# A change to a kernel

A Trainium2 kernel in raw Bass. Each change is traced through the code before it is run; then its result is given, and at the end why.

## The kernel

This version passes the check below. Parts that the changes do not touch are left out, as marked.

~~~python
from contextlib import ExitStack
import concourse.bass as bass
from concourse import mybir
F32 = mybir.dt.float32
BF16 = mybir.dt.bfloat16
I32 = mybir.dt.int32
ALU = mybir.AluOpType
ACT = mybir.ActivationFunctionType
P = 128
TILES = 4
GROUP = TILES * P
PAIR_TILES = 2 * TILES
PAIR = 2 * GROUP
LN_EPS = 1e-5
NO_ROW = 1 << 20
X, T, X1, XS, XD, ET, NORM_COLS = 0, 8, 16, 24, 28, 32, 36
def landed(i, ring=1, dmas=1):
    return 16 * dmas * (i // ring + 1)
def build(nc, x, edge_attr_T, src_cols, dst_cols, next_cols, dst_rows, prev_rows,
          bias_columns, free_rows, msg_W1, msg_W2, upd_W1, upd_W2, W1a, W1b, W2a, W2b, out):
    n_nodes, D = x.shape
# ... lines 22 to 28 stand in the diff
    row_map = nc.dram_tensor("row_map_scratch", [P * MAP_COLS, 1], I32, kind="Internal").ap()
    same_d = nc.dram_tensor("same_scratch", [EG, GROUP], F32, kind="Internal").ap()
    rcount_d = nc.dram_tensor("rcount_scratch", [EG, GROUP], F32, kind="Internal").ap()
    counts_d = nc.dram_tensor("counts_scratch", [2, EG, GROUP], BF16, kind="Internal").ap()
    ctx = ExitStack()
    with ctx:
        def sb(name, shape, dt=F32):
            return ctx.enter_context(nc.sbuf_tensor(name, shape, dt))
        def sem(name):
            return ctx.enter_context(nc.semaphore(name))
# ... lines 39 to 43 left out
        eps, first_root = sb("eps", [P, 1]), sb("first_root", [P, 1])
# ... lines 45 to 50 left out
        upd_W2s = sb("upd_W2s", [P, 1, P])
        W1as = sb("W1as", [P, 2, 2 * P])
        W1bs = sb("W1bs", [P, 2, P])
        W2as = sb("W2as", [P, 3, 2 * P])
        W2bs = sb("W2bs", [P, 2, P])
        cols = sb("cols", [P, 9])
        MSG_B1, MSG_B2, UPD_B1, B1A, B1B, B2A, GLOB = 0, 1, 2, 3, 5, 6, 8
        b2a_full = sb("b2a_full", [P, 2])
# ... lines 59 to 79 left out
        room = [sb(f"room{k}", [P, PAIR]) for k in range(27)]
# ... lines 81 to 83 left out
        n_x, n_x1 = take(4), take(4)
        n_xn, n_t, n_x1n, n_out = take(2), take(2), take(2), take(2)
        n_hT, n_uT, n_h1T, n_v0T, n_v1T = take(2), take(2), take(2), take(2), take(2)
        a_sdT = take(1)[0]
        a_room = [sb(f"a_room{k}", [P, GROUP]) for k in range(17)]
        a_xs, a_xd, a_xdn, a_attrT, a_sum, a_new = (
            a_room[0:2], a_room[2:6], a_room[6:8], a_room[8:10], a_room[10:12], a_room[12:14])
        a_xsn, a_mT, a_uT = a_room[14:17]
        a_t, a_same = sb("a_t", [P, GROUP]), sb("a_same", [P, GROUP])
        def row_room(k, dt=F32):
            return sb(f"row{k}", [EG, GROUP], dt)[:, :]
        half = [room[k // 2][:, (k % 2) * GROUP:(k % 2 + 1) * GROUP] for k in range(54)]
        v_half = 2 * room.index(n_v0T[0])
        o_half = 2 * room.index(n_out[0])
        samer, count, through, count2, ones_r, zeros_r = (half[v_half + k][0:EG, :] for k in range(6))
# ... lines 99 to 112 stand in the diff
                    return [sb(f"{name}_{what}{k}", [P, n, *shape]) for k in range(2)]
                self.stats = two("stats", 6)
                self.both, self.diff, self.sq = two("both"), two("diff"), two("sq")
                self.mean, self.sumsq, self.sd, self.rstd, self.shift = (
                    two("mean"), two("sumsq"), two("sd"), two("rstd"), two("shift"))
        an, bn = Norms("an", NORM_COLS), Norms("bn", 8)
        psT, psU, psV, psD = (ctx.enter_context(nc.psum_tensor(f"ps{k}", [P, PAIR], F32)) for k in "TUVD")
        psV_lo, psV_hi = psV[:, 0:GROUP], psV[:, GROUP:PAIR]
        cols_in, free_in, second_w_in = map(sem, ("cols_in", "free_in", "second_w_in"))
# ... lines 122 to 124 left out
        L = sems("lists", "idx same scan ends carry carry_col count rcount same_out counts_out rcount_out map_out")
        W = sems("folded", "pe dve rows_in")
        bias_in, bias_chain, bias_rows_in = map(sem, ("bias_in", "bias_chain", "bias_rows_in"))
        S = sems("batch", "stats link var sd norms")
        N = sems("n", "xn hb hT_ps hT u_ps uT d_ps t z zb x1n h1T_ps h1T v0_ps v1_ps v0T v1T o_ps out")
        n_x_in, n_x1_in, n_x1_stored = (slot_sems(f"n_{w}", 4) for w in ("x_in", "x1_in", "x1_stored"))
        n_out_stored = slot_sems("n_out_stored", 2)
        A = sems("a", "hb xsn xdn sd_ps sdT m_ps mT sum u_ps uT o_ps t z zb new")
        a_xs_in, a_attr_in, a_stored = (slot_sems(f"a_{w}", 2) for w in ("xs_in", "attr_in", "stored"))
        a_xd_in = slot_sems("a_xd_in", 4)
        a_same_in, a_counts_in = sem("a_same_in"), sem("a_counts_in")
        map_set, map_got = slot_sems("map_set", 4), slot_sems("map_got", 4)
        B = sems("b", "stats link var sd norms xsn xdn s_ps d_ps sT dT m_ps mT z_ps zT sum agg u_ps uT o_ps xb new")
        b_src_in, b_scattered, b_xd_in = (slot_sems(f"b_{w}", 4) for w in ("src_in", "scattered", "xd_in"))
        b_attr_in, b_same_in = slot_sems("b_attr_in", 2), slot_sems("b_same_in", 2)
        FIRST, END = -4, max(NP + 5, 2 * EG + 5)
        LAST_BATCH = max(NP + 1, 2 * EG + 1)
        B_FIRST, B_END = -4, EG + 3
# ... lines 143 to 154 stand in the diff
            return 0 <= e < EG
        def node_rows(t, p):
            first = min(p * PAIR, n_nodes - PAIR)
            return t[first:first + PAIR, :].rearrange("(p j) f -> p (j f)", p=P)
        def edge_rows(t, e):
            return t[e * GROUP:(e + 1) * GROUP, :].rearrange("(j p) f -> p j f", p=P)
        def tiles(t):
            return t[:, :].rearrange("p (j f) -> p j f", f=P)
        def tile(t, j):
            return t[:, j * P:(j + 1) * P]
        def list_row(t, e):
            return t[e:e + 1, :].broadcast_to([P, GROUP])
        block = ctx.enter_context(nc.Block())
        @block.sync
        def _(sp):
            def load_x(p):
# ... lines 171 to 176 stand in the diff
            sp.dma_start(nextc[:, :, :], next_cols).then_inc(next_in, 16)
            sp.dma_start(dstr, dst_rows).then_inc(rows_in, 16)
# ... lines 179 to 181 left out
            for s in range(FIRST, END):
# ... lines 183 to 220 left out
                if s % 2 == 0 and edge(e) and e > 0 or s == 1:
                    if edge(e - 1):
                        sp.wait_ge(A["u_ps"], e - 1 + 1)
                    for part in range(2):
                        sp.dma_start(a_counts[3 * part:3 * part + 3, :],
                                     counts_d[part][e:e + 1, :].broadcast_to([3, GROUP])).then_inc(a_counts_in, 16)
                p = s - 2
                if pair(p):
                    sp.wait_ge(n_x1_in[p % 4], landed(p, 4))
# ... lines 230 to 235 stand in the diff
                    if p == NP - 1:
# ... lines 237 to 266 stand in the diff
            def transposes(ps, src, n):
                for j in range(n):
                    last = pe.transpose(tile(ps, j), tile(src, j), ident[:, :])
                return last
            def product(ps, weights, h, parts):
                for k, (row, part) in enumerate(parts):
                    last = pe.matmul(ps, weights[:, row, h * P:(h + 1) * P], part,
                                     start=(k == 0), stop=(k == len(parts) - 1))
                return last
            def pair_product(ps, weights, row, h, src):
                for half_ in range(2):
                    part = slice(half_ * GROUP, (half_ + 1) * GROUP)
                    last = product(ps[:, part], weights, h, [(row, src[:, part])])
                return last
            def rows_product(ps, parts, weights, first, n):
                for j in range(first, first + n):
                    for h, part in enumerate(parts):
                        last = pe.matmul(tile(ps, j), tile(part, j), weights[:, h, :], start=(h == 0),
                                         stop=(h == len(parts) - 1))
                return last
# ... lines 287 to 306 left out
            def fold_second():
# ... lines 308 to 310 left out
                pe.matmul(psV[0:1, 896:1024], cols[:, MSG_B2:MSG_B2 + 1], upd_W1s[:, 1, :], start=True, stop=True
                          ).then_inc(W["pe"], 1)
# ... lines 313 to 318 stand in the diff
                even = s % 2 == 0
                p = s + 1
                if pair(p):
                    pe.wait_ge(N["xn"], p + 1)
                    if pair(p - 4):
# ... lines 324 to 330 stand in the diff
                    rows_product(psV, [a_uT], upd_W2s, 0, TILES).then_inc(A["o_ps"], 1)
                e = k
                if not even and edge(e):
                    pe.wait_ge(A["sdT"], e + 1)
                    pe.wait_ge(a_attr_in[e % 2], landed(e, 2))
                    if pair(s - 3):
                        pe.wait_ge(N["v1T"], s - 3 + 1)
# ... lines 338 to 354 left out
                if pair(p):
# ... lines 356 to 360 left out
                    pair_product(psU, upd_W1s, 0, 0, n_hT[p % 2]).then_inc(N["u_ps"], 1)
                if s == -1:
                    fold_first()
                p = s - 2
                if pair(p):
# ... lines 366 to 371 stand in the diff
                    pe.wait_ge(A["xsn"], e + 1)
                    if pair(s + 1):
                        pe.wait_ge(N["uT"], s + 1 + 1)
                    if pair(s - 3):
                        pe.wait_ge(N["v0T"], s - 3 + 1)
# ... lines 377 to 390 left out
                if pair(p):
                    pe.wait_ge(N["uT"], p + 1)
                    if pair(p - 4):
                        pe.wait_ge(N["out"], p - 4 + 1)
                    rows_product(psD, [n_uT[p % 2]], upd_W2s, 0, PAIR_TILES).then_inc(N["d_ps"], 1)
                if s == -1:
                    fold_second()
# ... lines 398 to 451 stand in the diff
                if bias is None:
                    return act.activation(out_, in_, ACT.Relu)
                return act.activation(out_, in_, ACT.Relu, bias=bias)
            def col(k):
                return cols[:, k:k + 1]
            def norm(b, first, n, dst, src, func=ACT.Relu):
                r = b % 2
                for j in range(n):
                    c = first + j
                    last = act.activation(tile(dst, j), tile(src, j), func,
                                          bias=an.shift[r][:, c:c + 1], scale=an.rstd[r][:, c:c + 1])
# ... lines 463 to 469 left out
            act.activation(first_root[:, :], eps[:, :], ACT.Sqrt, bias=eps[:, :], scale=1.0 / D)
            weights(msg_W1s, msg_W1, edge_w_in)
            weights(msg_W2s, msg_W2, edge_w_in)
            weights(W2as, W2a, last_w_in)
# ... lines 474 to 479 stand in the diff
                               ).then_inc(S["sd"], 1)
            for s in range(FIRST, END):
                k = s // 2
                even = s % 2 == 0
                p = s + 1
                if pair(p):
                    act.wait_ge(S["norms"], p - 2 + 3)
# ... lines 487 to 492 stand in the diff
                        act.wait_ge(b2a_ready, 1)
                        act.wait_ge(L["same_out"], 16)
# ... lines 495 to 497 left out
                    if pair(p - 2):
                        act.wait_ge(N["o_ps"], 2 * (p - 2 + 1))
# ... lines 500 to 506 stand in the diff
                    act.wait_ge(S["norms"], 2 * e - 1 + 3)
                    if edge(e - 1):
                        act.wait_ge(A["sd_ps"], e - 1 + 1)
                    norm(2 * e - 1, XS, TILES, a_xsn, a_xs[e % 2]).then_inc(A["xsn"], 1)
                if not even and edge(e):
                    act.wait_ge(A["m_ps"], e + 1)
# ... lines 513 to 547 left out
                if even and edge(e):
                    act.wait_ge(A["sd_ps"], e + 1)
                    if edge(e - 1):
                        act.wait_ge(A["u_ps"], e - 1 + 1)
                    relu(a_sdT[:, :], psU[:, :]).then_inc(A["sdT"], 1)
                if not even and edge(e):
                    act.wait_ge(A["u_ps"], e + 1)
                    if edge(e - 1):
                        act.wait_ge(A["o_ps"], e - 1 + 1)
# ... lines 557 to 601 stand in the diff
                for j in range(n):
                    last = dve.bn_stats(norms.stats[b % 2][:, first + j, :], tile(src, j))
                return last
            def variances(norms, r, link, n):
                st = norms.stats[r]
                dve.tensor_tensor(norms.diff[r][:, :], st[:, :, 1], st[:, :, 4], ALU.subtract).then_inc(link, 1)
                dve.tensor_tensor(norms.both[r][:, :], st[:, :, 2], st[:, :, 5], ALU.add)
                dve.wait_ge(link, 3 * n - 2)
                dve.scalar_tensor_tensor(out=norms.sq[r][:, :], in0=norms.diff[r][:, :], scalar=D / 4.0,
                                         in1=norms.diff[r][:, :], op0=ALU.mult, op1=ALU.mult).then_inc(link, 1)
                dve.scalar_tensor_tensor(out=norms.mean[r][:, :], in0=norms.diff[r][:, :], scalar=-0.5, in1=st[:, :, 1],
                                         op0=ALU.mult, op1=ALU.add)
                dve.wait_ge(link, 3 * n - 1)
                return dve.tensor_tensor(norms.sumsq[r][:, :], norms.sq[r][:, :], norms.both[r][:, :], ALU.add)
            def invert(norms, r, link, n):
                dve.reciprocal(norms.rstd[r][:, :], norms.sd[r][:, :]).then_inc(link, 1)
                dve.wait_ge(link, 3 * n)
                return dve.scalar_tensor_tensor(out=norms.shift[r][:, :], in0=norms.mean[r][:, :], scalar=-1.0,
                                                in1=norms.rstd[r][:, :], op0=ALU.mult, op1=ALU.mult)
            def affine(b, first, n, t, dst, z, z_done, zb):
                r = b % 2
                for j in range(n):
                    c = first + j
                    last = dve.scalar_tensor_tensor(out=tile(t, j), in0=tile(t, j), scalar=an.mean[r][:, c:c + 1],
                                                    in1=gamma_b, op0=ALU.subtract, op1=ALU.mult)
                    if j % TILES == TILES - 1:
                        last.then_inc(z, 1)
                for j in range(n):
                    c = first + j
                    if j % TILES == 0:
                        dve.wait_ge(z, z_done - (n - 1 - j) // TILES)
# ... lines 633 to 638 stand in the diff
                dve.memset(zeros_r, 0.0).then_inc(const_ready, 1)
                dve.wait_ge(lists_in, 32)
# ... lines 641 to 649 left out
                dve.tensor_tensor_scan(count, samer, ones_r, 0.0, ALU.mult, ALU.add).then_inc(L["scan"], 1)
                dve.tensor_tensor_scan(through, samer, zeros_r, 1.0, ALU.mult, ALU.add).then_inc(L["scan"], 1)
# ... lines 652 to 691 left out
            for r in range(2):
                last = dve.memset(an.stats[r][:, :, :], 0.0)
            dve.memset(one[:, :], 1.0)
            dve.memset(ones3[:, :], 1.0)
            dve.memset(eps[:, :], LN_EPS).then_inc(const_ready, 1)
            dve.wait_ge(const_ready, 1)
            last = None
# ... lines 699 to 704 stand in the diff
                        dve.wait_ge(free_in, 16)
                    dve.wait_ge(S["norms"], p + 3)
                    if pair(p - 4):
                        dve.wait_ge(n_x1_stored[p % 4], landed(p - 4, 4))
# ... lines 709 to 731 stand in the diff
                        dve.wait_ge(n_out_stored[p % 2], landed(p - 2, 2))
                    for half_ in range(2):
                        dve.wait_ge(N["o_ps"], 2 * p + half_ + 1)
                        part = slice(half_ * GROUP, (half_ + 1) * GROUP)
                        last_out = dve.tensor_tensor(n_out[p % 2][:, part], psD[:, part], n_x1[p % 4][:, part], ALU.add)
                    last_out.then_inc(N["out"], 1)
                e = k + 1
                if not even and edge(e):
                    dve.wait_ge(a_xs_in[e % 2], landed(e, 2, TILES))
                    stats(an, s, XS, TILES, a_xs[e % 2])
# ... lines 742 to 750 stand in the diff
                    dve.wait_ge(N["hb"], p + 1)
                    dve.tensor_tensor(n_t[p % 2][:, :], n_xn[p % 2][:, :], psD[:, :], ALU.add).then_inc(N["t"], 1)
# ... lines 753 to 762 stand in the diff
                if s == -1:
                    lists_second()
                p = s + 3
                if pair(p) and p != 1:
                    dve.wait_ge(n_x_in[p % 4], landed(p, 4))
                    last = stats(an, s + 1, X, PAIR_TILES, n_x[p % 4])
                if -2 <= s <= LAST_BATCH:
# ... lines 770 to 774 left out
                    if s >= 0 and not even and edge((s - 1) // 2):
                        dve.wait_ge(A["xdn"], (s - 1) // 2 + 1)
                    invert(an, s % 2, S["link"], s + 3).then_inc(S["norms"], 1)
                if s == -2:
                    lists_first()
# ... lines 780 to 789 stand in the diff
                    bias_split()
# ... lines 791 to 838 stand in the diff
            pool.wait_ge(ident_ready, 1)
            pool.affine_select(out=ident[:, :], in_=ident[:, :], compare_op=ALU.not_equal, fill=1.0, base=0,
                               pattern=[[-1, P]], channel_multiplier=1).then_inc(ident_ready, 1)
            def gather(dst, table, idx, semaphore):
                pool.indirect_dma_start(out=dst, out_offset=None, in_=table,
                                        in_offset=bass.IndirectOffsetOnAxis(ap=idx, axis=0)).then_inc(semaphore, 16)
            def scatter(table, idx, src, semaphore):
                pool.indirect_dma_start(out=table, in_=src, in_offset=None,
                                        out_offset=bass.IndirectOffsetOnAxis(ap=idx, axis=0),
                                        bounds_check=n_nodes - 1, oob_is_err=False).then_inc(semaphore, 16)
            def add_in(dst, src, semaphore):
# ... lines 850 to 855 stand in the diff
                even = s % 2 == 0
                if s == FIRST:
# ... lines 858 to 864 stand in the diff
                    if p == 0:
                        pool.wait_ge(free_in, 16)
                    pool.wait_ge(N["hT_ps"], p + 1)
                    add_row(n_xn[p % 2], upd_b2_b, PAIR_TILES).then_inc(N["hb"], 1)
                e = k
                if not even and edge(e):
# ... lines 871 to 883 stand in the diff
                        pool.wait_ge(A["new"], e - 4 + 1)
                    for j in range(TILES):
                        gather(tile(a_xd[e % 4], j), x, dstc[:, e, j:j + 1], a_xd_in[e % 4])
                e = k + 1
                if even and edge(e):
# ... lines 889 to 906 left out
                if edge(g):
                    if g == 0:
                        all_landed(pool, map_set, EG, TILES)
# ... lines 910 to 917 stand in the diff
                    if edge(g - 4):
                        pool.wait_ge(B["xsn"], g - 4 + 1)
                    for j in range(TILES):
                        gather(tile(b_xs[g % 4], j), x1_table, src_row[:, g, j:j + 1], b_src_in[g % 4])
                g = i + 1
                if edge(g):
                    pool.wait_ge(b_xd_in[g % 4], landed(g, 4))
                    if edge(g - 4):
                        pool.wait_ge(B["new"], g - 4 + 1)
                    pool.tensor_tensor(tiles(b_xb[g % 4]), tiles(b_xd[g % 4]), b2b_b.unsqueeze(1).broadcast_to([P, TILES, P]),
# ... lines 928 to 933 stand in the diff
def kernel(**inputs):
# ... lines 935 to 945 left out
    dst, none = a["dst"], np.full(1, -1, a["dst"].dtype)
# ... lines 947 to 969 left out
~~~

## The check

Each version is built for the chip and then run in the instruction-level simulator with its race detector on. The run must end, and the outputs must be finite and agree with the reference within bounds. A version can fail by a data race, a semaphore race, a deadlock, NaN or inf, wrong values, a read of memory that it has not written, or a refusal by the build. The simulator fills memory that was never written with NaN and refuses most reads of bytes that still belong to an earlier tile.

## Change 1, to the kernel above

~~~diff
--- before.py
+++ after.py
@@ -22,7 +22,7 @@
     NP = -(-n_nodes // PAIR)
     EG = src_cols.shape[1]
     n_edges = EG * GROUP
-    assert D == P and NP > 12 and EG >= 8
+    assert D == P and NP > 12 and NP == 2 * EG
     x1_table = nc.dram_tensor("x1_scratch", [n_nodes + n_edges, D], F32, kind="Internal").ap()
     x1, x1_edge = x1_table[0:n_nodes, :], x1_table[n_nodes:n_nodes + n_edges, :]
     MAP_COLS = -(-n_nodes // P)
@@ -99,14 +99,17 @@
         rcount = row_room("_rcount")
         dstr, prevr = (row_room(k, I32) for k in ("_dst", "_prev"))
         counts_hi, counts_lo = (sb(w, [EG, GROUP], BF16)[:, :] for w in ("counts_hi", "counts_lo"))
-        b_taken = [0]
-        def take_half(n):
-            b_taken[0] += n
-            return half[b_taken[0] - n:b_taken[0]]
-        b_xs, b_xd, b_xb, b_new = take_half(4), take_half(4), take_half(4), take_half(4)
-        b_xsn, b_xdn, b_attrT, b_sT, b_dT = take_half(2), take_half(2), take_half(2), take_half(2), take_half(2)
-        b_mT, b_uT = [take_half(2), take_half(2)], [take_half(2), take_half(2)]
-        b_zT, b_sum, b_agg, b_same, b_rcount = take_half(2), take_half(2), take_half(2), take_half(2), take_half(2)
+        def halves_of(rooms):
+            return [half[2 * room.index(r) + k] for r in rooms for k in range(2)]
+        def whole(ts):
+            return [t[:, :] for t in ts]
+        b_xs, b_xd = halves_of(n_x[0:2]), halves_of(n_x[2:4])
+        b_xsn, b_xdn, b_attrT, b_sT = (halves_of([r]) for r in (n_xn[0], n_xn[1], n_t[0], n_t[1]))
+        b_dT, b_zT = halves_of([n_hT[0]]), halves_of([n_hT[1]])
+        b_mT = [halves_of([n_uT[h]]) for h in range(2)]
+        b_same, b_rcount, b_xb, b_sum, b_agg = map(whole, (a_xs, a_attrT, a_xd, a_xdn, a_sum))
+        b_uT = [halves_of([n_v0T[h]]) for h in range(2)]
+        b_new = halves_of(n_x1[0:2])
         class Norms:
             def __init__(self, name, n):
                 def two(what, *shape):
@@ -143,12 +146,10 @@
         def all_landed(eng, slots, n, dmas=1):
             for k, s in enumerate(slots):
                 eng.wait_ge(s, 16 * dmas * len(range(k, n, len(slots))))
-        def first_phase_done(eng):
-            eng.wait_ge(N["out"], NP)
-            eng.wait_ge(A["new"], EG)
-            all_landed(eng, n_x1_stored, NP)
-            all_landed(eng, n_out_stored, NP)
-            all_landed(eng, a_stored, EG)
+        LAST = EG - 1
+        TAIL = NP
+        def t_batch(e):
+            return 2 * e + 3 - (e == LAST)
         def pair(p):
             return 0 <= p < NP
         def edge(e):
@@ -171,6 +172,29 @@
                 if pair(p - 4):
                     sp.wait_ge(N["xn"], p - 4 + 1)
                 sp.dma_start(n_x[p % 4][:, :], node_rows(x, p)).then_inc(n_x_in[p % 4], 16)
+            def store_x1_edge(e):
+                sp.wait_ge(A["new"], e + 1)
+                sp.dma_start(edge_rows(x1_edge, e), tiles(a_new[e % 2])).then_inc(a_stored[e % 2], 16)
+            def second_loads(i):
+                g = i + 3
+                if edge(g):
+                    if edge(g - 4):
+                        sp.wait_ge(B["xb"], g - 4 + 1)
+                        sp.wait_ge(B["xdn"], g - 4 + 1)
+                    sp.wait_ge(a_stored[g % 2], landed(g, 2))
+                    sp.dma_start(tiles(b_xd[g % 4]), edge_rows(x1_edge, g)).then_inc(b_xd_in[g % 4], 16)
+                g = i + 1
+                if edge(g):
+                    if edge(g - 2):
+                        sp.wait_ge(B["m_ps"], g - 2 + 1)
+                    sp.dma_start(b_attrT[g % 2][:, :], edge_attr_T[:, g * GROUP:(g + 1) * GROUP]
+                                 ).then_inc(b_attr_in[g % 2], 16)
+                g = i
+                if edge(g):
+                    if edge(g - 2):
+                        sp.wait_ge(B["agg"], g - 2 + 1)
+                    sp.dma_start(b_same[g % 2][:, :], list_row(same_d, g)).then_inc(b_same_in[g % 2], 16)
+                    sp.dma_start(b_rcount[g % 2][:, :], list_row(rcount_d, g)).then_inc(b_same_in[g % 2], 16)
             load_x(0)
             sp.dma_start(dstc[:, :, :], dst_cols).then_inc(lists_in, 16)
             sp.dma_start(srcc[:, :, :], src_cols).then_inc(lists_in, 16)
@@ -230,6 +254,17 @@
                     if p == NP - 1:
                         sp.wait_ge(n_x1_stored[(p - 1) % 4], landed(p - 1, 4))
                     sp.dma_start(node_rows(x1, p), n_x1[p % 4][:, :]).then_inc(n_x1_stored[p % 4], 16)
+                if s == TAIL + 1:
+                    store_x1_edge(LAST - 1)
+                if s == TAIL + 2:
+                    store_x1_edge(LAST)
+                    sp.wait_ge(L["rcount_out"], 16)
+                    sp.wait_ge(N["xn"], NP)
+                    sp.wait_ge(N["zb"], NP)
+                    sp.wait_ge(A["xdn"], EG)
+                    sp.wait_ge(A["m_ps"], EG)
+                    for i in range(B_FIRST, 1):
+                        second_loads(i)
                 p = s - 5
                 if pair(p):
                     sp.wait_ge(N["out"], p + 1)
@@ -237,30 +272,10 @@
                         sp.wait_ge(n_out_stored[(p - 1) % 2], landed(p - 1, 2))
                     sp.dma_start(node_rows(out, p), n_out[p % 2][:, :]).then_inc(n_out_stored[p % 2], 16)
                 e = k - 3
-                if s % 2 == 0 and edge(e):
-                    sp.wait_ge(A["new"], e + 1)
-                    sp.dma_start(edge_rows(x1_edge, e), tiles(a_new[e % 2])).then_inc(a_stored[e % 2], 16)
-            sp.wait_ge(L["rcount_out"], 16)
-            first_phase_done(sp)
-            for i in range(B_FIRST, B_END):
-                g = i + 3
-                if edge(g):
-                    if edge(g - 4):
-                        sp.wait_ge(B["xb"], g - 4 + 1)
-                        sp.wait_ge(B["xdn"], g - 4 + 1)
-                    sp.dma_start(tiles(b_xd[g % 4]), edge_rows(x1_edge, g)).then_inc(b_xd_in[g % 4], 16)
-                g = i + 1
-                if edge(g):
-                    if edge(g - 2):
-                        sp.wait_ge(B["m_ps"], g - 2 + 1)
-                    sp.dma_start(b_attrT[g % 2][:, :], edge_attr_T[:, g * GROUP:(g + 1) * GROUP]
-                                 ).then_inc(b_attr_in[g % 2], 16)
-                g = i
-                if edge(g):
-                    if edge(g - 2):
-                        sp.wait_ge(B["agg"], g - 2 + 1)
-                    sp.dma_start(b_same[g % 2][:, :], list_row(same_d, g)).then_inc(b_same_in[g % 2], 16)
-                    sp.dma_start(b_rcount[g % 2][:, :], list_row(rcount_d, g)).then_inc(b_same_in[g % 2], 16)
+                if s % 2 == 0 and edge(e) and e < LAST - 1:
+                    store_x1_edge(e)
+            for i in range(1, B_END):
+                second_loads(i)
             all_landed(sp, b_scattered, EG, TILES)
         @block.tensor
         def _(pe):
@@ -313,6 +328,42 @@
                 pe.wait_ge(L["carry"], 2)
                 pe.matmul(psV[0:EG, 2 * EG:2 * EG + 1], carries[:, 0:EG], one[:, :], start=True, stop=True
                           ).then_inc(L["carry_col"], 1)
+            ta_ps, tb_ps, z_ps, d_ps = psT[:, 0:GROUP], psT[:, GROUP:PAIR], psU[:, 0:GROUP], psU[:, GROUP:PAIR]
+            m_ps, u_ps = (psV_lo, psV_hi), (psD[:, 0:GROUP], psD[:, GROUP:PAIR])
+            def second(i):
+                g = i
+                if edge(g):
+                    r = g % 2
+                    pe.wait_ge(B["sT"], g + 1)
+                    pe.wait_ge(b_attr_in[r], landed(g, 2))
+                    product(m_ps[0], W1as, 0, [(0, b_sT[r]), (1, b_attrT[r])])
+                    product(m_ps[1], W1as, 1, [(0, b_sT[r]), (1, b_attrT[r])]).then_inc(B["m_ps"], 1)
+                g = i - 1
+                if edge(g):
+                    r = g % 2
+                    pe.wait_ge(B["dT"], g + 1)
+                    pe.wait_ge(B["agg"], g + 1)
+                    product(u_ps[0], W2as, 0, [(0, b_dT[r]), (1, b_agg[r])])
+                    product(u_ps[1], W2as, 1, [(0, b_dT[r]), (1, b_agg[r])]).then_inc(B["u_ps"], 1)
+                g = i
+                if edge(g):
+                    r = g % 2
+                    pe.wait_ge(B["mT"], g + 1)
+                    product(z_ps, W1bs, 0, [(0, b_mT[0][r]), (1, b_mT[1][r])]).then_inc(B["z_ps"], 1)
+                g = i + 1
+                if edge(g):
+                    r = g % 2
+                    pe.wait_ge(B["xsn"], g + 1)
+                    transposes(ta_ps, b_xsn[r], TILES).then_inc(B["s_ps"], 1)
+                    pe.wait_ge(B["xdn"], g + 1)
+                    transposes(tb_ps, b_xdn[r], TILES).then_inc(B["d_ps"], 1)
+                g = i - 1
+                if edge(g):
+                    r = g % 2
+                    if edge(g - 1):
+                        pe.wait_ge(B["new"], g - 1 + 1)
+                    pe.wait_ge(B["uT"], g + 1)
+                    rows_product(d_ps, [b_uT[0][r], b_uT[1][r]], W2bs, 0, TILES).then_inc(B["o_ps"], 1)
             pe.wait_ge(ident_ready, 2)
             for s in range(FIRST, END):
                 k = s // 2
@@ -324,7 +375,7 @@
                         pe.wait_ge(N["h1T"], p - 4 + 1)
                     transposes(psT, n_xn[p % 2], PAIR_TILES).then_inc(N["hT_ps"], 1)
                 e = k - 1
-                if even and edge(e):
+                if even and edge(e) and e < LAST:
                     pe.wait_ge(A["uT"], e + 1)
                     if pair(s - 3):
                         pe.wait_ge(N["v1T"], s - 3 + 1)
@@ -366,6 +417,8 @@
                     pe.wait_ge(N["x1n"], p + 1)
                     if pair(p + 3):
                         pe.wait_ge(N["hT"], p + 3 + 1)
+                    if s == TAIL:
+                        pe.wait_ge(A["t"], EG)
                     transposes(psT, n_x1n[p % 2], PAIR_TILES).then_inc(N["h1T_ps"], 1)
                 e = k
                 if even and edge(e):
@@ -398,54 +451,27 @@
                 p = s - 2
                 if pair(p):
                     pe.wait_ge(N["h1T"], p + 1)
-                    if even and edge(k - 1):
+                    if even and edge(k - 1) and k - 1 < LAST:
                         pe.wait_ge(A["t"], k - 1 + 1)
                     if not even and edge(k):
                         pe.wait_ge(A["uT"], k + 1)
                     pair_product(psV, W2as, 0, 1, n_h1T[p % 2]).then_inc(N["v1_ps"], 1)
+                    if s == TAIL - 1:
+                        rows_product(psT, [a_uT], upd_W2s, 0, TILES).then_inc(A["o_ps"], 1)
                     if even and edge(k):
                         pe.wait_ge(A["sdT"], k + 1)
                     if not even and pair(s + 1):
                         pe.wait_ge(N["uT"], s + 1 + 1)
                     pair_product(psU, W2as, 0, 0, n_h1T[p % 2]).then_inc(N["v0_ps"], 1)
-            ta_ps, tb_ps, z_ps, d_ps = psT[:, 0:GROUP], psT[:, GROUP:PAIR], psU[:, 0:GROUP], psU[:, GROUP:PAIR]
-            m_ps, u_ps = (psV_lo, psV_hi), (psD[:, 0:GROUP], psD[:, GROUP:PAIR])
-            first_phase_done(pe)
+                if s == TAIL + 1:
+                    pe.wait_ge(N["h1T"], NP)
+                    second(-1)
             pe.wait_ge(second_w_in, 32)
-            for i in range(B_FIRST, B_END):
-                g = i
-                if edge(g):
-                    r = g % 2
-                    pe.wait_ge(B["sT"], g + 1)
-                    pe.wait_ge(b_attr_in[r], landed(g, 2))
-                    product(m_ps[0], W1as, 0, [(0, b_sT[r]), (1, b_attrT[r])])
-                    product(m_ps[1], W1as, 1, [(0, b_sT[r]), (1, b_attrT[r])]).then_inc(B["m_ps"], 1)
-                g = i - 1
-                if edge(g):
-                    r = g % 2
-                    pe.wait_ge(B["dT"], g + 1)
-                    pe.wait_ge(B["agg"], g + 1)
-                    product(u_ps[0], W2as, 0, [(0, b_dT[r]), (1, b_agg[r])])
-                    product(u_ps[1], W2as, 1, [(0, b_dT[r]), (1, b_agg[r])]).then_inc(B["u_ps"], 1)
-                g = i
-                if edge(g):
-                    r = g % 2
-                    pe.wait_ge(B["mT"], g + 1)
-                    product(z_ps, W1bs, 0, [(0, b_mT[0][r]), (1, b_mT[1][r])]).then_inc(B["z_ps"], 1)
-                g = i + 1
-                if edge(g):
-                    r = g % 2
-                    pe.wait_ge(B["xsn"], g + 1)
-                    transposes(ta_ps, b_xsn[r], TILES).then_inc(B["s_ps"], 1)
-                    pe.wait_ge(B["xdn"], g + 1)
-                    transposes(tb_ps, b_xdn[r], TILES).then_inc(B["d_ps"], 1)
-                g = i - 1
-                if edge(g):
-                    r = g % 2
-                    if edge(g - 1):
-                        pe.wait_ge(B["new"], g - 1 + 1)
-                    pe.wait_ge(B["uT"], g + 1)
-                    rows_product(d_ps, [b_uT[0][r], b_uT[1][r]], W2bs, 0, TILES).then_inc(B["o_ps"], 1)
+            pe.wait_ge(N["v1T"], NP)
+            pe.wait_ge(N["v0T"], NP)
+            pe.wait_ge(N["out"], NP)
+            for i in range(0, B_END):
+                second(i)
         @block.scalar
         def _(act):
             def relu(out_, in_, bias=None):
@@ -474,6 +500,41 @@
             weights(W2bs, W2b, last_w_in)
             act.dma_start(free_b[:, :, :], free_rows.rearrange("(o k) f -> o k f", o=1).broadcast_to([P, 4, P])
                           ).then_inc(free_in, 16)
+            ta_ps, tb_ps, z_ps = psT[:, 0:GROUP], psT[:, GROUP:PAIR], psU[:, 0:GROUP]
+            m_ps, u_ps = (psV_lo, psV_hi), (psD[:, 0:GROUP], psD[:, GROUP:PAIR])
+            def second(i):
+                g = i
+                if edge(g):
+                    r = g % 2
+                    act.wait_ge(B["m_ps"], g + 1)
+                    relu(b_mT[0][r], m_ps[0], col(B1A))
+                    relu(b_mT[1][r], m_ps[1], col(B1A + 1)).then_inc(B["mT"], 1)
+                g = i - 1
+                if edge(g):
+                    r = g % 2
+                    act.wait_ge(B["u_ps"], g + 1)
+                    relu(b_uT[0][r], u_ps[0], b2a_full[:, 0:1])
+                    relu(b_uT[1][r], u_ps[1], b2a_full[:, 1:2]).then_inc(B["uT"], 1)
+                g = i
+                if edge(g):
+                    r = g % 2
+                    act.wait_ge(B["z_ps"], g + 1)
+                    if edge(g - 2):
+                        act.wait_ge(B["sum"], g - 2 + 1)
+                    act.activation(b_zT[r], z_ps, ACT.Identity, bias=col(B1B)).then_inc(B["zT"], 1)
+                g = i + 1
+                if edge(g):
+                    r = g % 2
+                    act.wait_ge(B["s_ps"], g + 1)
+                    relu(b_sT[r], ta_ps).then_inc(B["sT"], 1)
+                    act.wait_ge(B["d_ps"], g + 1)
+                    relu(b_dT[r], tb_ps).then_inc(B["dT"], 1)
+                g = i + 2
+                if edge(g):
+                    r = g % 2
+                    act.wait_ge(B["var"], g + 1)
+                    act.activation(bn.sd[r][:, :], bn.sumsq[r][:, :], ACT.Sqrt, bias=eps[:, :], scale=1.0 / D
+                                   ).then_inc(B["sd"], 1)
             def root(s):
                 act.wait_ge(S["var"], s + 3)
                 act.activation(an.sd[s % 2][:, :], an.sumsq[s % 2][:, :], ACT.Sqrt, bias=eps[:, :], scale=1.0 / D
@@ -487,6 +548,8 @@
                     if pair(p - 2):
                         act.wait_ge(N["t"], p - 2 + 1)
                     norm(p - 2, X, PAIR_TILES, n_xn[p % 2], n_x[p % 4]).then_inc(N["xn"], 1)
+                if s == TAIL + 1:
+                    root(s)
                 p = s - 3
                 if pair(p):
                     if p == 0:
@@ -500,7 +563,7 @@
                     relu(n_v1T[p % 2][:, :], psV[:, :], b2a_full[:, 1:2]).then_inc(N["v1T"], 1)
                     act.wait_ge(N["v0_ps"], p + 1)
                     relu(n_v0T[p % 2][:, :], psU[:, :], b2a_full[:, 0:1]).then_inc(N["v0T"], 1)
-                if 0 <= s <= LAST_BATCH:
+                if 0 <= s <= TAIL:
                     root(s)
                 e = k
                 if even and edge(e):
@@ -557,45 +620,15 @@
                     relu(a_uT[:, :], psV_hi, col(UPD_B1)).then_inc(A["uT"], 1)
                 if s in (-2, -1):
                     root(s)
+                if s == TAIL + 1:
+                    second(-2)
+                if s == TAIL + 3:
+                    second(-1)
                 if s == -1:
                     weights(W1as, W1a, second_w_in)
                     weights(W1bs, W1b, second_w_in)
-            ta_ps, tb_ps, z_ps = psT[:, 0:GROUP], psT[:, GROUP:PAIR], psU[:, 0:GROUP]
-            m_ps, u_ps = (psV_lo, psV_hi), (psD[:, 0:GROUP], psD[:, GROUP:PAIR])
-            first_phase_done(act)
-            for i in range(B_FIRST, B_END):
-                g = i
-                if edge(g):
-                    r = g % 2
-                    act.wait_ge(B["m_ps"], g + 1)
-                    relu(b_mT[0][r], m_ps[0], col(B1A))
-                    relu(b_mT[1][r], m_ps[1], col(B1A + 1)).then_inc(B["mT"], 1)
-                g = i - 1
-                if edge(g):
-                    r = g % 2
-                    act.wait_ge(B["u_ps"], g + 1)
-                    relu(b_uT[0][r], u_ps[0], b2a_full[:, 0:1])
-                    relu(b_uT[1][r], u_ps[1], b2a_full[:, 1:2]).then_inc(B["uT"], 1)
-                g = i
-                if edge(g):
-                    r = g % 2
-                    act.wait_ge(B["z_ps"], g + 1)
-                    if edge(g - 2):
-                        act.wait_ge(B["sum"], g - 2 + 1)
-                    act.activation(b_zT[r], z_ps, ACT.Identity, bias=col(B1B)).then_inc(B["zT"], 1)
-                g = i + 1
-                if edge(g):
-                    r = g % 2
-                    act.wait_ge(B["s_ps"], g + 1)
-                    relu(b_sT[r], ta_ps).then_inc(B["sT"], 1)
-                    act.wait_ge(B["d_ps"], g + 1)
-                    relu(b_dT[r], tb_ps).then_inc(B["dT"], 1)
-                g = i + 2
-                if edge(g):
-                    r = g % 2
-                    act.wait_ge(B["var"], g + 1)
-                    act.activation(bn.sd[r][:, :], bn.sumsq[r][:, :], ACT.Sqrt, bias=eps[:, :], scale=1.0 / D
-                                   ).then_inc(B["sd"], 1)
+            for i in range(0, B_END):
+                second(i)
         @block.vector
         def _(dve):
             def stats(norms, b, first, n, src):
@@ -633,6 +666,69 @@
                     last = dve.scalar_tensor_tensor(out=tile(dst, j), in0=tile(t, j), scalar=an.rstd[r][:, c:c + 1],
                                                     in1=beta_b, op0=ALU.mult, op1=ALU.add)
                 last.then_inc(zb, 1)
+            def scan(e):
+                dve.wait_ge(a_same_in, landed(e))
+                dve.wait_ge(A["mT"], e + 1)
+                before = 0.0
+                if edge(e - 1):
+                    dve.wait_ge(A["sum"], e - 1 + 1)
+                    before = a_sum[(e - 1) % 2][:, GROUP - 1:GROUP]
+                if edge(e - 2):
+                    dve.wait_ge(A["u_ps"], e - 2 + 1)
+                dve.tensor_tensor_scan(a_sum[e % 2][:, :], a_same[:, :], a_mT[:, :], before, ALU.mult, ALU.add
+                                       ).then_inc(A["sum"], 1)
+            def edge_affine(e):
+                dve.wait_ge(S["norms"], t_batch(e) + 3)
+                if edge(e - 2):
+                    dve.wait_ge(a_stored[e % 2], landed(e - 2, 2))
+                affine(t_batch(e), ET, TILES, a_t, a_new[e % 2], A["z"], e + 1, A["zb"])
+            def edge_sum(e, o_ps):
+                dve.wait_ge(A["o_ps"], e + 1)
+                dve.wait_ge(A["hb"], e + 1)
+                if e == LAST:
+                    dve.wait_ge(A["zb"], e)
+                dve.tensor_tensor(a_t[:, :], a_xdn[e % 2][:, :], o_ps, ALU.add).then_inc(A["t"], 1)
+            d_ps = psU[:, GROUP:PAIR]
+            def second(i):
+                g = i - 1
+                if edge(g):
+                    r = g % 2
+                    dve.wait_ge(b_same_in[r], landed(g, 2, 2))
+                    dve.wait_ge(B["zT"], g + 1)
+                    before = 0.0
+                    if edge(g - 1):
+                        dve.wait_ge(B["sum"], g - 1 + 1)
+                        before = b_sum[1 - r][:, GROUP - 1:GROUP]
+                    dve.tensor_tensor_scan(b_sum[r], b_same[r], b_zT[r], before, ALU.mult, ALU.add).then_inc(B["sum"], 1)
+                    dve.wait_ge(B["sum"], g + 1)
+                    dve.tensor_tensor(b_agg[r], b_sum[r], b_rcount[r], ALU.mult).then_inc(B["agg"], 1)
+                g = i + 1
+                if edge(g):
+                    dve.wait_ge(B["sd"], g + 1)
+                    r = g % 2
+                    invert(bn, r, B["link"], g + 1).then_inc(B["norms"], 1)
+                    for first, dst, src, done in ((0, b_xsn[r], b_xs[g % 4], B["xsn"]), (TILES, b_xdn[r], b_xd[g % 4], B["xdn"])):
+                        for j in range(TILES):
+                            c = first + j
+                            last = dve.tensor_scalar(tile(dst, j), tile(src, j), bn.mean[r][:, c:c + 1],
+                                                     bn.rstd[r][:, c:c + 1], ALU.subtract, ALU.mult)
+                        last.then_inc(done, 1)
+                g = i + 2
+                if edge(g):
+                    r = g % 2
+                    dve.wait_ge(b_src_in[g % 4], landed(g, 4, TILES))
+                    stats(bn, r, 0, TILES, b_xs[g % 4])
+                    dve.wait_ge(b_xd_in[g % 4], landed(g, 4))
+                    stats(bn, r, TILES, TILES, b_xd[g % 4]).then_inc(B["stats"], 1)
+                    dve.wait_ge(B["stats"], g + 1)
+                    variances(bn, r, B["link"], g + 1).then_inc(B["var"], 1)
+                g = i - 2
+                if edge(g):
+                    dve.wait_ge(B["o_ps"], g + 1)
+                    dve.wait_ge(B["xb"], g + 1)
+                    if edge(g - 4):
+                        dve.wait_ge(b_scattered[g % 4], landed(g - 4, 4, TILES))
+                    dve.tensor_tensor(b_new[g % 4], d_ps, b_xb[g % 4], ALU.add).then_inc(B["new"], 1)
             def lists_first():
                 dve.memset(carries[:, :], 0.0)
                 dve.memset(ones_r, 1.0)
@@ -699,6 +795,8 @@
             for s in range(FIRST, END):
                 k = s // 2
                 even = s % 2 == 0
+                if s == TAIL:
+                    scan(LAST)
                 p = s - 1
                 if pair(p):
                     if p == 0:
@@ -709,23 +807,18 @@
                         dve.wait_ge(N["out"], p - 4 + 1)
                     affine(p, T, PAIR_TILES, n_t[p % 2], n_x1[p % 4], N["z"], 2 * (p + 1), N["zb"])
                 e = k - 1
-                if even and edge(e):
-                    dve.wait_ge(a_same_in, landed(e))
-                    dve.wait_ge(A["mT"], e + 1)
-                    before = 0.0
-                    if edge(e - 1):
-                        dve.wait_ge(A["sum"], e - 1 + 1)
-                        before = a_sum[(e - 1) % 2][:, GROUP - 1:GROUP]
-                    if edge(e - 2):
-                        dve.wait_ge(A["u_ps"], e - 2 + 1)
-                    dve.tensor_tensor_scan(a_sum[e % 2][:, :], a_same[:, :], a_mT[:, :], before, ALU.mult, ALU.add
-                                           ).then_inc(A["sum"], 1)
+                if even and edge(e) and e < LAST:
+                    scan(e)
                 e = k - 2
-                if even and edge(e):
-                    dve.wait_ge(S["norms"], 2 * e + 3 + 3)
-                    if edge(e - 2):
-                        dve.wait_ge(a_stored[e % 2], landed(e - 2, 2))
-                    affine(2 * e + 3, ET, TILES, a_t, a_new[e % 2], A["z"], e + 1, A["zb"])
+                if even and edge(e) and e < LAST:
+                    edge_affine(e)
+                if s == TAIL + 1:
+                    edge_affine(LAST)
+                    dve.wait_ge(n_x1_in[(NP - 1) % 4], landed(NP - 1, 4))
+                    last = stats(an, s, X1, PAIR_TILES, n_x1[(NP - 1) % 4])
+                    last.then_inc(S["stats"], 1)
+                    dve.wait_ge(S["stats"], s + 3)
+                    variances(an, s % 2, S["link"], s + 3).then_inc(S["var"], 1)
                 p = s - 4
                 if pair(p):
                     if pair(p - 2):
@@ -742,9 +835,13 @@
                     dve.wait_ge(a_xd_in[e % 4], landed(e, 4, TILES))
                     last = stats(an, s, XD, TILES, a_xd[e % 4])
                 p = s - 2
-                if pair(p):
+                if pair(p) and s <= TAIL:
                     dve.wait_ge(n_x1_in[p % 4], landed(p, 4))
                     last = stats(an, s, X1, PAIR_TILES, n_x1[p % 4])
+                if s == TAIL:
+                    edge_sum(LAST, psT[:, 0:GROUP])
+                    dve.wait_ge(A["t"], EG)
+                    last = stats(an, s, ET, TILES, a_t)
                 p = s
                 if pair(p):
                     dve.wait_ge(N["d_ps"], p + 1)
@@ -753,10 +850,10 @@
                     dve.wait_ge(N["t"], p + 1)
                     last = stats(an, s, T, PAIR_TILES, n_t[p % 2])
                 e = k - 1
-                if not even and edge(e):
+                if not even and edge(e) and e < LAST:
                     dve.wait_ge(A["t"], e + 1)
                     last = stats(an, s, ET, TILES, a_t)
-                if -2 <= s <= LAST_BATCH:
+                if -2 <= s <= TAIL:
                     last.then_inc(S["stats"], 1)
                     dve.wait_ge(S["stats"], s + 3)
                     variances(an, s % 2, S["link"], s + 3).then_inc(S["var"], 1)
@@ -780,10 +877,11 @@
                     dve.wait_ge(n_x_in[1], landed(1, 4))
                     last = stats(an, s + 1, X, PAIR_TILES, n_x[1])
                 e = k - 1
-                if even and edge(e):
-                    dve.wait_ge(A["o_ps"], e + 1)
-                    dve.wait_ge(A["hb"], e + 1)
-                    dve.tensor_tensor(a_t[:, :], a_xdn[e % 2][:, :], psV_lo, ALU.add).then_inc(A["t"], 1)
+                if even and edge(e) and e < LAST:
+                    edge_sum(e, psV_lo)
+                if s == TAIL + 2:
+                    second(-2)
+                    second(-1)
                 if s == 0:
                     lists_third()
                 if s == 1:
@@ -791,48 +889,8 @@
                 if s == NP - 2:
                     dve.wait_ge(L["rcount"], 1)
                     dve.reciprocal(rcount, rcount).then_inc(L["rcount"], 1)
-            d_ps = psU[:, GROUP:PAIR]
-            first_phase_done(dve)
-            for i in range(B_FIRST, B_END):
-                g = i - 1
-                if edge(g):
-                    r = g % 2
-                    dve.wait_ge(b_same_in[r], landed(g, 2, 2))
-                    dve.wait_ge(B["zT"], g + 1)
-                    before = 0.0
-                    if edge(g - 1):
-                        dve.wait_ge(B["sum"], g - 1 + 1)
-                        before = b_sum[1 - r][:, GROUP - 1:GROUP]
-                    dve.tensor_tensor_scan(b_sum[r], b_same[r], b_zT[r], before, ALU.mult, ALU.add).then_inc(B["sum"], 1)
-                    dve.wait_ge(B["sum"], g + 1)
-                    dve.tensor_tensor(b_agg[r], b_sum[r], b_rcount[r], ALU.mult).then_inc(B["agg"], 1)
-                g = i + 1
-                if edge(g):
-                    dve.wait_ge(B["sd"], g + 1)
-                    r = g % 2
-                    invert(bn, r, B["link"], g + 1).then_inc(B["norms"], 1)
-                    for first, dst, src, done in ((0, b_xsn[r], b_xs[g % 4], B["xsn"]), (TILES, b_xdn[r], b_xd[g % 4], B["xdn"])):
-                        for j in range(TILES):
-                            c = first + j
-                            last = dve.tensor_scalar(tile(dst, j), tile(src, j), bn.mean[r][:, c:c + 1],
-                                                     bn.rstd[r][:, c:c + 1], ALU.subtract, ALU.mult)
-                        last.then_inc(done, 1)
-                g = i + 2
-                if edge(g):
-                    r = g % 2
-                    dve.wait_ge(b_src_in[g % 4], landed(g, 4, TILES))
-                    stats(bn, r, 0, TILES, b_xs[g % 4])
-                    dve.wait_ge(b_xd_in[g % 4], landed(g, 4))
-                    stats(bn, r, TILES, TILES, b_xd[g % 4]).then_inc(B["stats"], 1)
-                    dve.wait_ge(B["stats"], g + 1)
-                    variances(bn, r, B["link"], g + 1).then_inc(B["var"], 1)
-                g = i - 2
-                if edge(g):
-                    dve.wait_ge(B["o_ps"], g + 1)
-                    dve.wait_ge(B["xb"], g + 1)
-                    if edge(g - 4):
-                        dve.wait_ge(b_scattered[g % 4], landed(g - 4, 4, TILES))
-                    dve.tensor_tensor(b_new[g % 4], d_ps, b_xb[g % 4], ALU.add).then_inc(B["new"], 1)
+            for i in range(0, B_END):
+                second(i)
         @block.gpsimd
         def _(pool):
             pool.memset(ident[:, :], 0.0).then_inc(ident_ready, 1)
@@ -850,6 +908,9 @@
                 pool.dma_start(dst, src, accum_op=ALU.add).then_inc(semaphore, 16)
             def add_row(t, row, n):
                 return pool.tensor_tensor(tiles(t), tiles(t), row.unsqueeze(1).broadcast_to([P, n, P]), ALU.add)
+            def add_edge_x(e):
+                pool.wait_ge(A["zb"], e + 1)
+                pool.tensor_tensor(a_new[e % 2][:, :], a_new[e % 2][:, :], a_xd[e % 4][:, :], ALU.add).then_inc(A["new"], 1)
             SET_SLOT, GET_SLOT = 0, EG
             for s in range(FIRST, END):
                 k = s // 2
@@ -858,7 +919,7 @@
                     pool.wait_ge(lists_in, 32)
                 if pair(s - 1):
                     pool.wait_ge(N["zb"], s - 1 + 1)
-                if even and edge(k - 2):
+                if even and edge(k - 2) and s < TAIL:
                     pool.wait_ge(A["zb"], k - 2 + 1)
                 p = s if s > 0 else 0 if s == -1 else -1
                 if pair(p):
@@ -871,13 +932,15 @@
                     pool.wait_ge(A["sd_ps"], e + 1)
                     add_row(a_xdn[e % 2], upd_b2_b, TILES).then_inc(A["hb"], 1)
                 e = k - 2
-                if not even and edge(e):
-                    pool.wait_ge(A["zb"], e + 1)
-                    pool.tensor_tensor(a_new[e % 2][:, :], a_new[e % 2][:, :], a_xd[e % 4][:, :], ALU.add
-                                       ).then_inc(A["new"], 1)
+                if not even and edge(e) and e < LAST - 1:
+                    add_edge_x(e)
                 p = s - 1
                 if pair(p):
                     add_in(n_x1[p % 4][:, :], node_rows(x, p), n_x1_in[p % 4])
+                if s == TAIL:
+                    add_edge_x(LAST - 1)
+                if s == TAIL + 1:
+                    add_edge_x(LAST)
                 e = k + 2
                 if not even and edge(e):
                     if edge(e - 4):
@@ -910,8 +973,10 @@
                     for j in range(TILES):
                         gather(src_row[:, g, j:j + 1], row_map, srcc[:, g, j:j + 1], map_got[g % 4])
             all_landed(pool, map_got, EG, TILES)
-            first_phase_done(pool)
-            pool.wait_ge(free_in, 16)
+            all_landed(pool, n_x1_stored, NP)
+            all_landed(pool, a_stored, EG)
+            pool.wait_ge(N["xn"], NP)
+            pool.wait_ge(A["xdn"], EG)
             for i in range(B_FIRST, B_END):
                 g = i + 3
                 if edge(g):
@@ -928,6 +993,8 @@
                                        ALU.add).then_inc(B["xb"], 1)
                 g = i - 3
                 if edge(g):
+                    if g == 0:
+                        all_landed(pool, n_out_stored, NP)
                     pool.wait_ge(B["new"], g + 1)
                     for j in range(TILES):
                         scatter(out, rowidx[:, g, j:j + 1], tile(b_new[g % 4], j), b_scattered[g % 4])
~~~

### Trace

1. Hunks in order.
- Assert: now `NP == 2 * EG`.
- Second-phase buffers: the `b_*` tiles move onto `n_x`, `n_xn`, `n_t`, `n_hT`, `n_uT`, `n_v0T`, `n_x1` and the `a_*` rooms.
- `first_phase_done` goes; `LAST`, `TAIL`, `t_batch` arrive.
- SP: the last two `x1_edge` stores move up; `second_loads` for i = -4..0 sits at s = TAIL+2.
- PE: last-edge `o_ps` goes to psT at TAIL-1; `second(-1)` at TAIL+1.
- ACT: `root` moves at TAIL+1; `second(-2)` at TAIL+1, `second(-1)` at TAIL+3.
- DVE: last edge's scan, sum and affine move up; `second(-2)`, `second(-1)` at TAIL+2.
- Pool: last edge adds at TAIL and TAIL+1; narrower waits before gathers; `n_out_stored` wait before scatter 0.

2. Example numbers: NP = 16, EG = 8, LAST = 7, TAIL = 16, END = 21, LAST_BATCH = 17. `t_batch(7)` = 16 and `t_batch(6)` = 15. The input sizes behind the assert are left out, so that equality is unverified.

3. Last edge, s = 15 on PE. Does `rows_product(psT, [a_uT], ...)` overwrite live data? hT for pair 16 does not exist. h1T(13) was drained, since `pe.wait_ge(N["h1T"], p + 1)` precedes. `a_uT` is covered by `A["uT"], k + 1` = 8. The result fills bank 0 of psT. At s = 16, h1T(14) waits `A["t"], EG`, so DVE has read the bank. Even s = 16 skips psV's `A["t"]` wait, and nothing from that edge is in psV. Closed.

4. DVE at s = 16. `scan(7)` runs first; mT(7) comes from ACT at s = 15. PE's `u_ps` needs the sum, then uT, then `o_ps`; DVE reaches `edge_sum(7)` later in the same iteration, so no cycle. `a_t` was consumed by `edge_affine(6)`, guarded by `dve.wait_ge(A["zb"], e)` = 7. ET stats become batch 16: `last` is the ET stats and increments once through `-2 <= s <= TAIL`.
At s = 17, `edge_affine(7)` waits norms 19, which is batch 16. X1 stats of pair 15 then form batch 17, with their own increment; the common block is skipped for s = 17, while the invert block still runs under LAST_BATCH. Counts match `s + 3` = 20, and ACT roots 17 exactly once.

5. Stores. `a_new[1]` for edge 7 needs edge 5 landed: SP stores 5 at s = 16 (5 < 6), 6 at s = 17, 7 at s = 18. Pool adds 5 at s = 15, 6 at s = 16 after add_in(15), and 7 at s = 17. The dropped Pool `zb` wait at TAIL is repeated inside `add_edge_x`. X1(15) stats need add_in(15), which precedes. No cycle. Each semaphore slot has one store in flight, because the affine waits for the previous one; `a_stored` waits are unambiguous.

6. Is there a deadlock from PE blocking in `second(-1)` at s = 17? It waits `B["xsn"]`, made by DVE at s = 18 after out(14), which needs `N["o_ps"]` of pair 14. The PE lines that issue that product are left out. If it belonged to s = 18, the kernel would hang. The printed lines can place it.
DVE's `t(p)` uses p = s. PE's line `pe.wait_ge(A["uT"], k + 1)` at odd s = 2k+1 means `A["u_ps"]`(k) is issued by then. `u_ps` reads `a_sum`, whose slot reuse waits on `u_ps`, and scan(k) is at DVE s = 2k+2. All left-out PE slots precede the `d_ps` block.

7. If `d_ps` used p = s, DVE at s = 2k+1 would wait for `d_ps` before reaching scan(k), while PE waited for scan(k) before `d_ps`; the passing kernel would hang. Hence `d_ps` has p = s+1. It waits out(p-4) = out(s-3), so the output product before it in psD is pair s-3. At s = 17 that is pair 14, before `second(-1)`. Out(14) can finish and the hang suspicion closes.

8. Rest of that rendezvous. v0T(14) is made by ACT at s = 17 ahead of `second(-2)`. DVE's `second(-2)` makes var(0), ACT makes sd(0), and DVE's `second(-1)` inverts and writes xsn and xdn. PE resumes and issues o_ps(15) at s = 18 once ACT's s = 18 has made v0T(15). ACT meets `s_ps` only at s = 19. DVE's out(15) at s = 19 needs out(13) stored, which SP issues at s = 18 after the second loads. Those need a_new(7), A xdn, m_ps and zb, all earlier. No cycle.

9. Are all loads needed at s = 18 reachable? Pool's gathers wait for all x1 and edge stores; SP issues those by s = 18 before blocking on anything from the second phase. `g - 4`, `g - 2` waits are absent for the first loads (g at most 3, 1, 0). `L["rcount_out"]` has its issuer in left-out lines; DVE supplies the reciprocal at s = 14.

10. Buffer reuse.
- `b_xs`, `b_xd` on n_x: Pool and SP wait `N["xn"], NP`.
- `b_attrT` on n_t[0]: `N["zb"], NP`, the last reader being the affine.
- `b_same` on a_xs, `b_rcount` on a_attrT: `A["m_ps"], EG`, which follows the xsn transposes and the attribute product.
- `b_xb` on a_xd: `A["xdn"], EG`, while Pool's own last add is before the stores it waited for.
- `b_xsn`, `b_xdn` on n_xn: the transposes and `t` precede DVE's write.
- `b_sum`, `b_agg` on a_xdn, a_sum: DVE has seen `A["o_ps"]` 8, which follows `u_ps`, and then `A["t"]`, EG, which covers its own last read of a_xdn.
- `b_sT`, `b_dT`, `b_zT`, `b_mT`, `b_uT`: ACT writes them after PE products ordered behind the old reads.
- `b_new` on n_x1[0:2]: the stores landed before Pool's gathers, and DVE waits `b_src_in`; its own out reads came earlier.
No pair of new names shares a room half.

11. PSUM in the second phase. ta and tb are separate 2 KiB banks of psT. The Trainium skill's PSUM page makes a same-bank access by two engines an error, so the order matters: h1T(15) is drained by `N["h1T"], NP`. psU, psV and psD are entered after the loop waits v1T, v0T and out, all NP. tb of g = 1 follows dT(0): ACT issues it before sd(1), which feeds norms(1) and xdn(1). Preserved with `second(-1)` split off.

12. Scatter into `out` waits all node stores at g = 0. The dropped `free_in` wait on Pool remains at p = 0, before b2b_b is used. Operands are the same kinds and sizes as before: `whole` yields [P, GROUP], the shape of a half.

13. Weighing: the riskiest new access is PE's `second(-1)` at s = 17, closed by the s-3 placement of `o_ps` that step 7 derives. No uncovered reuse was found. Residual risk lies in left-out lines and the size equality. The forecast is a pass.

Verdict before the run: it passes the check (chance of passing: 80 in 100).

### Result

The version passed the check.

## Why change 1 passed

A near version failed with a data race:

~~~text
RaceCondition: Single-core race (core 0)
WRITE(a_t) without proper synchronization with prior op READ(a_t) which is DVE instruction #5986, but this WRITE is only synchronized with DVE instructions through #5985.
Prior Instruction I-24493 : DVE TensorScalarPtr wait:S[a_z]>=48 out=[dt.float32@a_room13_set:[[512, 128], [1, 128]]] in=[dt.float32@a_t_set:[[512, 128], [1, 128]], dt.float32@an_rstd1_set+32:[[36, 128], [1, 1]], dt.float32@free_b_set+128:[[512, 128], [1, 128]]] op0=AluOpType.mult reverse0=False op1=AluOpType.add reverse1=False apply_transpose=False is_tensor_scalar_addr=False is_scalar_tensor_tensor=True is_tensor_tensor_scan=False negate_second_output=False 
[cut]
~~~

From that version to this one:

~~~diff
--- before.py
+++ after.py
@@ -686,4 +686,6 @@
                 dve.wait_ge(A["o_ps"], e + 1)
                 dve.wait_ge(A["hb"], e + 1)
+                if e == LAST:
+                    dve.wait_ge(A["zb"], e)
                 dve.tensor_tensor(a_t[:, :], a_xdn[e % 2][:, :], o_ps, ALU.add).then_inc(A["t"], 1)
             d_ps = psU[:, GROUP:PAIR]
~~~

The place that could most easily have broken is `a_t`. `edge_affine(LAST - 1)` ends with products that read `a_t` and write `a_new`. On the `s == TAIL` path, `edge_sum(LAST, psT[:, 0:GROUP])` then overwrites `a_t`. For other edges, `edge_sum` comes after the common batch block, where `dve.wait_ge(S["stats"], s + 3)` waits for a Vector instruction issued after the affine. At TAIL the sum stands before that wait, and waits on `A["o_ps"]` and `A["hb"]` do not cover the affine's last reads.

`dve.wait_ge(A["zb"], e)` does: `zb` is incremented by the affine's last instruction, so count LAST means edge LAST - 1 is finished.

The near version lacks only that wait and its `if e == LAST:`. Its message names a read of `a_t` by a Vector product with `a_z>=48`, so e = 47, writing `a_room13`, which is `a_new[1]`; the write was ordered only through the instruction before it. The writer is cut off, but the only lines that differ stand before the write in `edge_sum(LAST)`, which follows `edge_affine(LAST - 1)`; so it is `edge_sum(48)`, which makes EG 49. The rule is the message's: program order on DVE is not taken as synchronization. A chip run of either version is not run.

The trace in hindsight. The forecast was right. Step 4 decided it: it quoted the `A["zb"]` guard on `a_t` and gave its value for the eight-edge example. It did not explain why the ordinary path needs no such wait. Steps 6 and 7 rested on left-out product lines and placed them by inference; step 9 left the issuer of `rcount_out` unseen, and step 2 the sizes. The pass settles the size equality and the hang suspicion for the tested inputs. Step 13 ranked the early `second(-1)` as the riskiest access; the near version's run shows the `a_t` reuse to be a real one too.

To carry over. When a last-iteration sum is moved ahead of a batch block, check whether a wait in that block was what ordered the buffer's earlier same-engine reads, and whether the moved copy has its own wait.
